# A change to a kernel

A Trainium2 kernel in raw Bass. Each change is traced through the code before it is run; then its result is given, and at the end why.

## The inputs

From the reference program:

~~~python
kernel_name = 'mk_hybrid_d1_jaxref_r8_e00b52'
~~~

The reference program's inputs, by name, type and shape:

~~~text
L0_attn_a_x: float32 [8, 512, 128]
L0_attn_a_w_qkv: float32 [3072, 128]
L0_attn_a_w_fproj: float32 [64, 32]
L0_attn_a_b_fproj: float32 [64]
L0_attn_a_w_out: float32 [128, 1024]
L0_attn_a_b_out: float32 [128]
L0_attn_b_wq: float32 [128, 128]
L0_attn_b_bq: float32 [128]
L0_attn_b_wk: float32 [128, 128]
L0_attn_b_bk: float32 [128]
L0_attn_b_wv: float32 [128, 128]
L0_attn_b_bv: float32 [128]
L0_attn_b_wo: float32 [128, 128]
L0_attn_b_bo: float32 [128]
L0_ffn_w1: float32 [512, 128]
L0_ffn_b1: float32 [512]
L0_ffn_w2: float32 [128, 512]
L0_ffn_b2: float32 [128]
~~~

## The kernel

This version passes the check below. Parts that the changes do not touch are left out, as marked.

~~~python
from contextlib import ExitStack
import numpy as np
import concourse.bass as bass
from concourse import mybir
F32 = mybir.dt.float32
F16 = mybir.dt.float16
BF16 = mybir.dt.bfloat16
ALU = mybir.AluOpType
ACT = mybir.ActivationFunctionType
AX = mybir.AxisListType
P = 128
BATCH, SEQ, DIM = 8, 512, 128
TOKENS = BATCH * SEQ
TILES = TOKENS // P
BLOCK = 512
TPB = BLOCK // P
BLOCKS = TOKENS // BLOCK
EPS = 1e-5
WSCALE = 64.0
# ... lines 20 to 26 left out
B_HEADS, B_HEAD, CHUNK = 16, 8, 128
CHUNKS = SEQ // CHUNK
B_GROUPS = B_HEADS // 4
B_SCALE = float(B_HEAD) ** -0.5
HIDDEN = 512
HT = HIDDEN // P
def at_least(eng, sem, value):
    if not isinstance(value, int) or value > 0:
        eng.wait_ge(sem, value)
class Space:
    def __init__(self, nc, ctx, tag):
        self.nc, self.ctx, self.tag = nc, ctx, tag
    def sb(self, name, shape, dt):
        return self.ctx.enter_context(self.nc.sbuf_tensor(f"{self.tag}_{name}", shape, dt))
    def ps(self, name, shape):
        return self.ctx.enter_context(self.nc.psum_tensor(f"{self.tag}_{name}", shape, F32))
    def sem(self, name):
        return self.ctx.enter_context(self.nc.semaphore(f"{self.tag}_{name}"))
class Norm:
    def __init__(self, s, ident, minus_half, bank):
        self.ident, self.minus_half, self.bank = ident, minus_half, bank
# ... lines 48 to 58 left out
        self.normed_ready = s.sem("normed_ready")
        self.turned = s.sem("turned")
        self.hi_ready = s.sem("xt_hi_ready")
        self.xt_ready = s.sem("xt_ready")
# ... lines 63 to 79 left out
    def pool_rstd(self, pool, n):
        pool.wait_ge(self.moments_ready, n + 1)
        pool.tensor_tensor(self.rstd[:], self.var_eps[:], self.minus_half[:, 0:TPB],
                           ALU.pow).then_inc(self.rstd_ready, 1)
    def dve_apply(self, dve, n, x4):
        dve.wait_ge(self.rstd_ready, n + 1)
        for t in range(TPB):
            dve.tensor_scalar(self.normed[:, t, :], x4[:, t, :], self.mean[:, t:t + 1], self.rstd[:, t:t + 1],
                              ALU.subtract, ALU.mult).then_inc(self.normed_ready, 1)
    def pe_turn(self, pe, n):
        pe.wait_ge(self.normed_ready, TPB * n + TPB)
        for t in range(TPB):
            last = pe.transpose(self.bank[:, t * P:(t + 1) * P], self.normed[:, t, :], self.ident[:])
        last.then_inc(self.turned, 1)
    def act_hi(self, act, n, hi):
        act.wait_ge(self.turned, n + 1)
        act.activation(hi, self.bank[:], ACT.Copy).then_inc(self.hi_ready, 1)
    def dve_lo(self, dve, n, hi, lo):
        dve.wait_ge(self.hi_ready, n + 1)
        dve.tensor_tensor(lo, self.bank[:], hi, ALU.subtract).then_inc(self.xt_ready, 1)
# ... lines 100 to 103 left out
def prepare(nc, d, x_all, ident, minus_half, wa, wf, wb):
    SLICE = KINDS * A_INNER // BLOCKS
# ... lines 106 to 122 left out
        turn_bank = s.ps("turn_bank", [P, BLOCK])
        four_bank = s.ps("four_bank", [P, SEQ])
        alpha_bank = s.ps("alpha_bank", [P, SEQ])
        norm = Norm(s, ident, minus_half, turn_bank)
# ... lines 127 to 138 left out
        bias_added = s.sem("bias_added")
# ... lines 140 to 150 left out
        block = ctx.enter_context(nc.Block())
# ... lines 152 to 170 left out
            def x_block(n):
                return x_all[:, bass.ds(n * TPB, TPB), :]
# ... lines 173 to 195 left out
            dve.tensor_reduce(wf["alpha1"][:], w1_raw[:], AX.X, ALU.add,
                              apply_absolute_value=True).then_inc(alpha1_sum, 1)
            dve.wait_ge(masks_ready, 4)
            dve.scalar_tensor_tensor(out=wf["sign1"][:], in0=w1t_raw[:], scalar=0.0, in1=below[:, 0, :],
                                     op0=ALU.is_gt, op1=ALU.subtract).then_inc(done, 1)
# ... lines 201 to 204 left out
            dve.tensor_scalar(wf["alpha1"][:], wf["alpha1"][:], 1.0 / DIM, None, ALU.mult).then_inc(done, 1)
# ... lines 206 to 216 left out
            dve.tensor_tensor(wf["w2"][:], alpha_bank[:, 0:DIM].unsqueeze(1).to_broadcast([P, HT, DIM]), wf["w2"][:],
                              ALU.mult).then_inc(done, 1)
        @block.gpsimd
        def _(pool):
            def add_bias(n):
                pool.wait_ge(norm.normed_ready, TPB * n + TPB)
                x4 = x_all[:, bass.ds(n * TPB, TPB), :]
                pool.tensor_tensor(x4, x4, b_out[:].unsqueeze(1).to_broadcast([P, TPB, DIM]),
                                   ALU.add).then_inc(bias_added, 1)
# ... lines 226 to 267 left out
def attention_a(nc, x_all, ident, wa):
    xt_hi, xt_lo, w_hi, w_lo, wo, cos, sin, four = (
        wa[k] for k in ("xt_hi", "xt_lo", "w_hi", "w_lo", "wo", "cos", "sin", "four"))
    STEPS = BATCH * A_PAIRS
    UNITS = SEQ // P
    HQ = 2
    HEADCOLS = A_HEAD + 1
    with ExitStack() as ctx:
# ... lines 276 to 284 left out
        unit = s.sb("unit", [P, P], BF16)
        neg_max = s.sb("neg_max", [P, UNITS, HQ], BF16)
# ... lines 287 to 291 left out
        scores = s.ps("scores", [P, HQ, SEQ])
        turned = s.ps("turned", [P, 2, HQ, TPB, P])
        pv = s.ps("pv", [P, 2 * HQ, P])
# ... lines 295 to 306 left out
        scores_ready = s.sem("scores_ready")
# ... lines 308 to 310 left out
        exp_ready = s.sem("exp_ready")
# ... lines 312 to 322 left out
            def __init__(self, number, residue, batch):
                self.number, self.residue, self.batch = number, residue, batch
            def ahead(self, by):
                at = self.residue + by
                return Step(self.number + by, at % A_PAIRS, self.batch + at // A_PAIRS)
# ... lines 328 to 344 left out
        def run(eng, step):
            for n in range(-2, STEPS + 2):
                step(Step(n, n % A_PAIRS, n // A_PAIRS))
# ... lines 348 to 357 left out
        block = ctx.enter_context(nc.Block())
# ... lines 359 to 609 left out
        def _(dve):
# ... lines 611 to 617 left out
            def maxima(g, u):
                n = 4 * g.number + u
                dve.wait_ge(scores_ready, n + 1)
                if not g.first():
                    dve.wait_ge(turned_ready, n - 3)
                dve.tensor_reduce(neg_max[:, u, :], scores[:], AX.X, ALU.max, negate=True).then_inc(max_ready, 1)
# ... lines 624 to 630 left out
            def normalise(g, half):
                n = 2 * g.number + half
                dve.wait_ge(pv_ready, 2 * n + 2)
                dve.reciprocal(inv_sum[:], pv[:, :, A_HEAD]).then_inc(inv_ready, 1)
# ... lines 635 to 639 left out
            def add_out(g):
                dve.wait_ge(sum_ready, g.quad() + 1)
                x4 = x_all[:, bass.ds(g.batch * TPB, TPB), :].rearrange("p t c -> p (t c)")
                dve.tensor_tensor(x4, side[:], x4, ALU.add).then_inc(x_added, 1)
            def step(g):
                last, nxt, later = g.ahead(-1), g.ahead(1), g.ahead(2)
                if g.at(-2):
                    dve.memset(v_hi[:], 1.0).then_inc(ones_set, 1)
                    dve.tensor_copy(unit[:], ident[:]).then_inc(unit_set, 1)
# ... lines 649 to 663 left out
                if nxt.there():
                    maxima(nxt, 0)
                if g.there():
                    probs_lo(g, 2)
                if nxt.there():
                    maxima(nxt, 1)
                if last.there() and last.residue % 4 == 3:
                    add_out(last)
# ... lines 672 to 807 stand in the diff
    HQ = 2
    ROWS = 32
    INTER = B_HEADS * CHUNKS
# ... lines 811 to 816 stand in the diff
        apart = s.sb("apart", [P, TPB], F32)
        squares = s.sb("squares", [P, TPB], F32)
        var_eps = s.sb("var_eps", [P, TPB], F32)
        rstd = s.sb("rstd", [P, TPB], F32)
        shift = s.sb("shift", [P, TPB], F32)
        normed = s.sb("normed", [P, TPB, DIM], F32)
        xt_hi = s.sb("xt_hi", [P, SEQ], F16)
        xt_lo = s.sb("xt_lo", [P, SEQ], F16)
# ... lines 825 to 828 left out
        q_stack = s.sb("q_stack", [P, 2, B_GROUPS, SEQ], F16)
        k_stack = s.sb("k_stack", [P, 2, B_GROUPS, SEQ], F16)
        v_dense = s.sb("v_dense", [P, CHUNKS, DIM], F32)
        v_cols = s.sb("v_cols", [P, 2, CHUNKS, B_HEADS, ROWS], F32)
# ... lines 833 to 841 left out
        vmo_hi = s.sb("vmo_hi", [P, 2, DIM], F16)
        vmo_lo = s.sb("vmo_lo", [P, 2, DIM], F16)
        causal = s.sb("causal", [P, CHUNKS, B_HEADS, CHUNKS], BF16)
        unit = s.sb("unit", [P, P], BF16)
        one_rows = s.sb("one_rows", [P, SEQ], F16)
        mean_col = s.sb("mean_col", [P, 1], F32)
        v_scale = s.sb("v_scale", [P, 1], F32)
# ... lines 849 to 853 left out
        inter_probs = s.sb("inter_probs", [P, CHUNKS + 1, INTER], F32)
        at_hi = s.sb("at_hi", [P, 2, SEQ], F16)
        at_lo = s.sb("at_lo", [P, 2, SEQ], F16)
        neg_max = s.sb("neg_max", [P, 2, UH], BF16)
        probs_t = s.sb("probs_t", [P, 2, HQ, B_GROUPS, CHUNK], F32)
        heads_t = s.sb("heads_t", [P, 2, 4, CHUNK], F32)
        inv_sum = s.sb("inv_sum", [P, B_GROUPS, 4], F32)
# ... lines 861 to 870 stand in the diff
        vm_out = small[0:INTER, 128:128 + DIM]
        tables_set = s.sem("tables_set")
        stacks_zero = s.sem("stacks_zero")
        columns_zero = s.sem("columns_zero")
        rows_zero = s.sem("rows_zero")
        columns_set = s.sem("columns_set")
# ... lines 877 to 881 left out
        normed_ready = s.sem("normed_ready")
        xt_ready = s.sem("xt_ready")
# ... lines 884 to 915 left out
        scores_ready = s.sem("scores_ready")
        max_ready = s.sem("max_ready")
        turned_ready = s.sem("turned_ready")
        exp_ready = s.sem("exp_ready")
        pv_ready = s.sem("pv_ready")
        pv_copied = s.sem("pv_copied")
        back_ready = s.sem("back_ready")
        inv_ready = s.sem("inv_ready")
        back_taken = s.sem("back_taken")
        ot_ready = s.sem("ot_ready")
        ot_hi_ready = s.sem("ot_hi_ready")
        ot_split = s.sem("ot_split")
        op_ready = s.sem("op_ready")
        out_added = s.sem("out_added")
        def is_last(b, steps=1):
# ... lines 931 to 941 stand in the diff
            return x_all[:, bass.ds(n * TPB, TPB), :]
        def chunk(c):
            return slice(c * CHUNK, (c + 1) * CHUNK)
        def unit_heads(u):
            return [2 * (u % 2) + i for i in range(HQ)]
        block = ctx.enter_context(nc.Block())
        @block.tensor
        def _(pe):
            def turn_x(n):
                pe.wait_ge(normed_ready, TPB * n + TPB)
                at_least(pe, at_split, n)
                for t in range(TPB):
                    mm = pe.transpose(side[:, chunk(t)], normed[:, t, :], ident[:])
                mm.then_inc(xt_ready, 1)
# ... lines 956 to 959 left out
            def project_k(n):
                pe.wait_ge(xt_split, n + 1)
                project(1, k_ready)
            def project_q(n):
                pe.wait_ge(k_summed, n + 1)
                project(0, q_ready)
            def project_v(n):
# ... lines 967 to 973 left out
                mm.then_inc(v_ready, 1)
# ... lines 975 to 981 left out
            def means_out(n):
                pe.wait_ge(vm_own, 2 * n + 2)
                three_products(pe, vm_out, vm_own_hi[:].rearrange("p h c -> p (h c)"),
                               vm_own_lo[:].rearrange("p h c -> p (h c)"), w["o_hi"][:],
                               w["o_lo"][:]).then_inc(vmo_ready, 1)
# ... lines 987 to 1008 left out
            def stacks_ready(b):
                pe.wait_ge(k_stacked, MOVES * b + MOVES)
                pe.wait_ge(q_stacked, MOVES * b + MOVES)
            def score(par, u, i, g):
                c, r = u // 2, unit_heads(u)[i]
                rows = slice(ROWS * r, ROWS * r + ROWS)
                return pe.matmul(scores[:, i, g, :], q_stack[rows, par, g, chunk(c)], k_stack[rows, par, g, chunk(c)],
                                 start=True, stop=True)
# ... lines 1017 to 1021 left out
            def both_scores(b, par, u):
# ... lines 1023 to 1033 left out
                for g in range(B_GROUPS):
                    for i in range(HQ):
                        mm = turned_score(par, u, i, g)
                    if g == B_GROUPS - 1:
                        mm.then_inc(turned_ready, 1)
                    if more:
                        for i in range(HQ):
                            mm = score(next_par, next_u, i, g)
                        if g == B_GROUPS - 1:
                            mm.then_inc(scores_ready, 1)
            def values(b, par, u):
# ... lines 1045 to 1047 left out
                pe.wait_ge(exp_ready, UNITS * b + u + 1)
                if u % 2 == 0:
                    at_least(pe, pv_copied, CHUNKS * b + c)
                for i, r in enumerate(unit_heads(u)):
                    for g in range(B_GROUPS):
                        mm = pe.matmul(pv[ROWS * g:ROWS * g + ROWS, r, :], v_cols[:, par, c, 4 * g + r, :],
                                       probs_t[:, u % 2, i, g, :], start=True, stop=True)
# ... lines 1055 to 1060 stand in the diff
                mm.then_inc(back_ready, 1)
            def turn_out(p, par):
                pe.wait_ge(back_taken, CHUNKS * p + CHUNKS)
                if is_last(p, 2):
                    pe.wait_ge(at_split, SEQS)
                    pe.wait_ge(out_added, p)
                else:
                    pe.wait_ge(q_split, p + 3)
                for c in range(CHUNKS):
                    mm = pe.transpose(side[:, chunk(c)], heads_out[:, par, c, :], ident[:])
                mm.then_inc(ot_ready, 1)
            def project_out(p, par):
# ... lines 1073 to 1077 left out
                for c in range(CHUNKS):
# ... lines 1079 to 1082 left out
                    mm = three_products(pe, to, ot_hi[:, chunk(c)], ot_lo[:, chunk(c)], w["o_hi"][:], w["o_lo"][:],
                                        first=False)
                mm.then_inc(op_ready, 1)
            def step(b, par):
                nxt, n, p = 1 - par, b + 1, b - 1
                for u in range(UNITS):
# ... lines 1089 to 1110 left out
                    elif not is_first(b):
                        values(p, nxt, UNITS - 1)
                    if u == 1 and not is_first(b):
                        turn_back(p, 3)
                    if u % 2 == 1 and u > 1:
# ... lines 1116 to 1144 stand in the diff
                act.wait_ge(shift_ready, n + 1)
                at_least(act, xt_ready, n)
                x4 = x_block(n)
                for t in range(TPB):
                    act.activation(normed[:, t, :], x4[:, t, :], ACT.Identity, bias=shift[:, t:t + 1],
                                   scale=rstd[:, t:t + 1]).then_inc(normed_ready, 1)
            def x_hi(n):
                act.wait_ge(xt_ready, n + 1)
                at_least(act, v_ready, n)
                act.activation(xt_hi[:], side[:], ACT.Copy).then_inc(xt_hi_ready, 1)
            def key_hi(n):
                act.wait_ge(k_ready, n + 1)
                at_least(act, k_stacked, MOVES * n)
                act.activation(k_hi[:], side[:], ACT.Copy, scale=1.0 / WSCALE).then_inc(k_hi_ready, 1)
            def query_hi(n):
                act.wait_ge(q_ready, n + 1)
                at_least(act, q_stacked, MOVES * n)
                at_least(act, si_ready, n)
                act.activation(q_hi[:], side[:], ACT.Copy, scale=Q_SCALE).then_inc(q_hi_ready, 1)
            def move_query(n, par, g):
                rows = B_HEAD * 4
                act.wait_ge(q_hi_ready, n + 1)
                at_least(act, turned_ready, UNITS * (n - 1))
                for c in (0, 1):
                    act.dma_start(q_stack[c:P:4, par, g, :], q_hi[g * rows:(g + 1) * rows, :]).then_inc(q_stacked, 16)
            def value_dense(n):
                act.wait_ge(v_ready, n + 1)
                at_least(act, v_columns, n)
                at_least(act, vm_ready, n)
                act.activation(v_dense[:].rearrange("p c f -> p (c f)"), side[:],
                               ACT.Copy).then_inc(v_copied, 1)
            def inter_exps(n):
                act.wait_ge(si_taken, n + 1)
                at_least(act, inter_probs_ready, n)
                act.activation(inter_exp[:], inter[:], ACT.Exp).then_inc(inter_exp_ready, 1)
            def means_hi(n, par):
                act.wait_ge(vmo_ready, n + 1)
                at_least(act, op_ready, n - 1)
                act.activation(vmo_hi[0:INTER, par, :], vm_out, ACT.Copy).then_inc(vmo_hi_ready, 1)
            def inter_hi(n, par):
                act.wait_ge(at_ready, n + 1)
                at_least(act, op_ready, n - 1)
                act.activation(at_hi[:, par, :], side[:], ACT.Copy).then_inc(at_hi_ready, 1)
# ... lines 1188 to 1198 stand in the diff
                act.activation(ot_hi[:], side[:], ACT.Copy).then_inc(ot_hi_ready, 1)
            def step(b, par):
                nxt, n, p = 1 - par, b + 1, b - 1
                for u in range(UNITS):
                    exps(b, u)
                    if not is_last(b):
# ... lines 1205 to 1216 left out
                        if u == 7:
                            means_hi(n, nxt)
                            inter_hi(n, nxt)
                    if u == 3 and not is_first(b):
                        out_hi(p)
                    if u == 0 and not is_first(b):
                        copy_heads(p, 3)
                    if u % 2 == 0 and u > 0:
# ... lines 1225 to 1248 stand in the diff
                rows = B_HEAD * 4
                for g in range(B_GROUPS):
                    for c in copies:
                        sp.dma_start(to[c:P:4, par, g, :], src[g * rows:(g + 1) * rows, :]).then_inc(done, 16)
            def stack(n, par):
                at_least(sp, turned_ready, UNITS * (n - 1))
                sp.wait_ge(k_hi_ready, n + 1)
                move(k_stack, par, (0, 2), k_hi, k_stacked)
                sp.wait_ge(k_split, n + 1)
                move(k_stack, par, (1,), k_lo, k_stacked)
                sp.wait_ge(q_split, n + 1)
                move(q_stack, par, (2,), q_lo, q_stacked)
# ... lines 1261 to 1266 stand in the diff
                pool.wait_ge(moments_ready, n + 1)
                at_least(pool, normed_ready, TPB * n)
                pool.tensor_tensor(rstd[:], var_eps[:], minus_half[:, 0:TPB], ALU.pow).then_inc(rstd_ready, 1)
                pool.wait_ge(rstd_ready, n + 1)
                pool.tensor_tensor(shift[:], neg_mean[:], rstd[:], ALU.mult).then_inc(shift_ready, 1)
# ... lines 1272 to 1278 left out
            def key_means(n):
                own(n, km_hi, km_lo, km_own_hi, km_own_lo, km_split, si_ready, km_own)
            def value_means(n):
                own(n, vm_hi, vm_lo, vm_own_hi, vm_own_lo, vm_split, vmo_ready, vm_own)
            def value_columns(n, par):
# ... lines 1284 to 1289 left out
            def inter_normalise(n):
# ... lines 1291 to 1296 left out
            def step(b, par):
                n = b + 1
                if not is_last(b):
                    key_means(n)
                    if not is_last(b, 2):
                        row_scale(b + 2)
# ... lines 1303 to 1318 stand in the diff
                half = DIM // 2
                x4 = x_block(n)
                at_least(dve, shift_ready, n)
                for t in range(TPB):
                    dve.bn_stats(stats[:, t, :], x4[:, t, :]).then_inc(stats_ready, 1)
                dve.wait_ge(stats_ready, TPB * n + TPB)
                dve.tensor_tensor(neg_mean[:], stats[:, :, 1], stats[:, :, 4], ALU.add).then_inc(moment_steps, 1)
                dve.tensor_tensor(apart[:], stats[:, :, 1], stats[:, :, 4], ALU.subtract).then_inc(moment_steps, 1)
                dve.tensor_tensor(squares[:], stats[:, :, 2], stats[:, :, 5], ALU.add).then_inc(moment_steps, 1)
# ... lines 1328 to 1332 left out
                dve.tensor_tensor(squares[:], squares[:], apart[:], ALU.add).then_inc(moment_steps, 1)
                dve.wait_ge(moment_steps, 6 * n + 6)
                dve.tensor_scalar(var_eps[:], squares[:], 1.0 / DIM, EPS, ALU.mult, ALU.add).then_inc(moments_ready, 1)
            def x_lo(n):
                dve.wait_ge(xt_hi_ready, n + 1)
                dve.tensor_tensor(xt_lo[:], side[:], xt_hi[:], ALU.subtract).then_inc(xt_split, 1)
            def key_lo(n):
# ... lines 1340 to 1342 left out
                dve.tensor_reduce(km_sum[:], side[:].rearrange("p (c t) -> p c t", c=CHUNKS), AX.X,
                                  ALU.add).then_inc(k_summed, 1)
            def key_means(n):
                dve.wait_ge(k_summed, n + 1)
                at_least(dve, km_own, 2 * n)
                dve.tensor_scalar(km_hi[:], km_sum[:], 1.0 / (WSCALE * CHUNK), None, ALU.mult).then_inc(km_split, 1)
# ... lines 1349 to 1351 left out
            def query_lo(n):
                dve.wait_ge(q_hi_ready, n + 1)
                dve.scalar_tensor_tensor(out=q_lo[:], in0=side[:], scalar=Q_SCALE, in1=q_hi[:], op0=ALU.mult,
                                         op1=ALU.subtract).then_inc(q_split, 1)
            def inter_shift(n):
# ... lines 1357 to 1359 left out
                dve.tensor_reduce(inter_max[:], quads(side[:, 0:CHUNKS * INTER]), AX.X, ALU.max).then_inc(si_max, 1)
# ... lines 1361 to 1364 left out
            def inter_sums(n):
                dve.wait_ge(inter_exp_ready, n + 1)
                dve.tensor_reduce(inter_sum[:], inter_exp[:].rearrange("p (i j) -> p i j", j=CHUNKS), AX.X,
                                  ALU.add).then_inc(inter_summed, 1)
# ... lines 1369 to 1371 left out
            def value_means(n):
# ... lines 1373 to 1377 left out
            def means_lo(n, par):
                dve.wait_ge(vmo_hi_ready, n + 1)
                dve.tensor_tensor(vmo_lo[0:INTER, par, :], vm_out, vmo_hi[0:INTER, par, :], ALU.subtract).then_inc(vmo_split, 1)
            def inter_lo(n, par):
                dve.wait_ge(at_hi_ready, n + 1)
                dve.tensor_tensor(at_lo[:, par, :], side[:], at_hi[:, par, :],
                                  ALU.subtract).then_inc(at_split, 1)
# ... lines 1385 to 1391 stand in the diff
                dve.reciprocal(inv_sum[:], back[:, :, :, B_HEAD].rearrange("p r g -> p g r")).then_inc(inv_ready, 1)
                dve.wait_ge(inv_ready, CHUNKS * b + c + 1)
                dve.tensor_tensor(heads_out[:, par, c, :].rearrange("p (g r e) -> p g r e", g=B_GROUPS, r=4),
                                  back[:, :, :, 0:B_HEAD].rearrange("p r g e -> p g r e"),
                                  inv_sum[:].unsqueeze(3).to_broadcast([P, B_GROUPS, 4, B_HEAD]),
                                  ALU.mult).then_inc(back_taken, 1)
# ... lines 1398 to 1400 left out
            def add_out(p):
                dve.wait_ge(op_ready, p + 1)
                x4 = x_block(p)
                dve.scalar_tensor_tensor(out=x4, in0=side[:].rearrange("p (t f) -> p t f", t=TPB),
                                         scalar=1.0 / WSCALE, in1=x4, op0=ALU.mult, op1=ALU.add).then_inc(out_added, 1)
            def step(b, par):
                nxt, n, p = 1 - par, b + 1, b - 1
                for u in range(UNITS):
# ... lines 1409 to 1430 left out
                    if u == 3 and not is_first(b):
                        out_lo(p)
                    if u == 5 and not is_last(b):
                        value_means(n)
                    if u == 6 and not is_first(b):
                        add_out(p)
# ... lines 1437 to 1475 stand in the diff
        x_all = s.sb("x_all", [P, TILES, DIM], F32)
        ident = s.sb("ident", [P, P], F32)
        minus_half = s.sb("minus_half", [P, TPB], F32)
        wf = {"sign1": s.sb("sign1", [P, HIDDEN], F16), "w2": s.sb("w2", [P, HT, DIM], F32),
              "alpha1": s.sb("alpha1", [P, HT], F32),
              "b1": s.sb("b1", [P, HT], F32), "b2": s.sb("b2", [P, DIM], F32)}
        wb = {f"{k}_{half}": s.sb(f"{k}_{half}", [P, DIM], F16) for k in "qkvo" for half in ("hi", "lo")}
        wb["bias_rows"] = s.sb("bias_rows", [P, 4, DIM], F16)
        wb["own_rows"] = s.sb("own_rows", [P, B_HEADS], F16)
        with ExitStack() as keep:
            a = Space(nc, keep, "aw")
            wa = {"xt_hi": a.sb("xt_hi", [P, TOKENS], F16), "xt_lo": a.sb("xt_lo", [P, TOKENS], F16),
                  "w_hi": a.sb("w_hi", [P, KINDS, A_INNER], F16), "w_lo": a.sb("w_lo", [P, KINDS, A_INNER], F16),
                  "wo": a.sb("wo", [P, A_PAIRS, DIM], F32),
                  "cos": a.sb("cos", [P, 2, SEQ], F32), "sin": a.sb("sin", [P, 2, SEQ], F32),
# ... lines 1491 to 1499 stand in the diff
    d["x"] = f["attn_a_x"].reshape(TILES, P, DIM).transpose(1, 0, 2)
    wq, wk, wv = f["attn_a_w_qkv"].reshape(3, A_HEADS, A_HEAD, DIM)
    kinds = [wq, wk, wv]
    d["w_a"] = np.stack([w.reshape(A_INNER, DIM).T for w in kinds], axis=1)
# ... lines 1504 to 1519 left out
    w1, w2 = f["ffn_w1"], f["ffn_w2"]
# ... lines 1521 to 1543 left out
~~~

## The check

Each version is built for the chip and then run in the instruction-level simulator with its race detector on. The run must end, and the outputs must be finite and agree with the reference within bounds. A version can fail by a data race, a semaphore race, a deadlock, NaN or inf, wrong values, a read of memory that it has not written, or a refusal by the build. The simulator fills memory that was never written with NaN and refuses most reads of bytes that still belong to an earlier tile. The race detector takes semaphore waits and drains, with what follows from them, as order. Queue order serves between TensorE's matmuls and transposes, except in the row-tile case below; on another engine it does not order a compute instruction's write after an earlier compute instruction's read, whatever the distance. It also counts as data races, when nothing orders them, two engines on one PSUM bank and 32-partition quadrant, reads included; two matmuls from different row tiles of one tiling mode into one bank and quadrant; and two Pool instructions in which different Q7 cores both read or both write the same 16 partitions, the cores being counted from each operand's start partition. A wait on an engine's compute instruction covers its earlier compute instructions. Most reads of SBUF or PSUM bytes last written under another tensor's name are refused, padding included.

## Change 1, to the kernel above

~~~diff
--- before.py
+++ after.py
@@ -672,136 +672,107 @@
                 if g.there():
                     normalise(g, 0)
             run(dve, step)
-def feed_forward(nc, x_all, ident, minus_half, w, tag, out=None):
-    with ExitStack() as ctx:
+class FeedForward:
+    def __init__(self, nc, ctx, x_all, ident, minus_half, w, tag, banks):
         s = Space(nc, ctx, tag)
-        xt_hi = s.sb("xt_hi", [P, 2, BLOCK], F16)
-        xt_lo = s.sb("xt_lo", [P, 2, BLOCK], F16)
-        hidden = s.sb("hidden", [P, 2, HT, BLOCK], F32)
-        turn_bank = s.ps("turn_bank", [P, BLOCK])
-        up = s.ps("up", [P, HT, BLOCK])
-        down = s.ps("down", [P, TPB, DIM])
-        norm = Norm(s, ident, minus_half, turn_bank)
-        up_ready = s.sem("up_ready")
-        gelu_ready = s.sem("gelu_ready")
-        down_ready = s.sem("down_ready")
-        bias_added = s.sem("bias_added")
-        summed = s.sem("summed")
-        def x_block(n):
-            if isinstance(n, int):
-                return x_all[:, n * TPB:(n + 1) * TPB, :]
-            return x_all[:, bass.ds(n * TPB, TPB), :]
-        def steps(eng, step):
-            with eng.Fori(0, BLOCKS // 2 - 2) as i:
-                step(2 * i, 0)
-                step(2 * i + 1, 1)
-            for n in range(BLOCKS - 4, BLOCKS):
-                step(n, n % 2)
-        def has(n):
-            return not isinstance(n, int) or n < BLOCKS
-        stored = s.sem("stored")
-        block = ctx.enter_context(nc.Block())
-        if out is not None:
-            @block.sync
-            def _(sp):
-                with sp.Fori(0, BLOCKS) as n:
-                    at = bass.ds(n * TPB, TPB)
-                    sp.wait_ge(summed, n + 2)
-                    sp.dma_start(out[:, at, :], x_all[:, at, :]).then_inc(stored, 16)
-                sp.wait_ge(stored, 16 * BLOCKS)
-        @block.tensor
-        def _(pe):
-            def expand(n, par):
-                pe.wait_ge(norm.xt_ready, n + 1)
-                for j in range(HT):
-                    if not (isinstance(n, int) and n == 0):
-                        pe.wait_ge(gelu_ready, HT * n - HT + j + 1)
-                    hid = slice(j * P, (j + 1) * P)
-                    pe.matmul(up[:, j, :], w["sign1"][:, hid], xt_hi[:, par, :], start=True, stop=False)
-                    pe.matmul(up[:, j, :], w["sign1"][:, hid], xt_lo[:, par, :], start=False,
-                              stop=True).then_inc(up_ready, 1)
-            def contract(n, par):
-                pe.wait_ge(gelu_ready, HT * n + HT)
-                pe.wait_ge(summed, n + 1)
-                for t in range(TPB):
-                    tok = slice(t * P, (t + 1) * P)
-                    for j in range(HT):
-                        mm = pe.matmul(down[:, t, :], hidden[:, par, j, tok], w["w2"][:, j, :], start=(j == 0),
-                                       stop=(j == HT - 1))
-                mm.then_inc(down_ready, 1)
-            def step(n, par):
-                if has(n + 1):
-                    expand(n + 1, 1 - par)
-                if has(n + 2):
-                    norm.pe_turn(pe, n + 2)
-                contract(n, par)
-            pe.sem_inc(down_ready, 1)
-            norm.pe_turn(pe, 0)
-            expand(0, 0)
-            norm.pe_turn(pe, 1)
-            steps(pe, step)
-        @block.scalar
-        def _(act):
-            def gelu(n, par, j):
-                act.wait_ge(up_ready, HT * n + j + 1)
-                act.activation(hidden[:, par, j, :], up[:, j, :], ACT.Gelu, bias=w["b1"][:, j:j + 1],
-                               scale=w["alpha1"][:, j:j + 1]).then_inc(gelu_ready, 1)
-            def activate(n, par):
-                at_least(act, down_ready, n)
-                for j in range(HT):
-                    gelu(n, par, j)
-            def step(n, par):
-                if has(n + 1):
-                    activate(n + 1, 1 - par)
-                if has(n + 2):
-                    norm.act_hi(act, n + 2, xt_hi[:, par, :])
-            norm.act_hi(act, 0, xt_hi[:, 0, :])
-            norm.act_hi(act, 1, xt_hi[:, 1, :])
-            activate(0, 0)
-            steps(act, step)
-        @block.gpsimd
-        def _(pool):
-            def add_bias(n):
-                pool.wait_ge(norm.normed_ready, TPB * n + TPB)
-                x4 = x_block(n)
-                pool.tensor_tensor(x4, x4, w["b2"][:].unsqueeze(1).to_broadcast([P, TPB, DIM]),
-                                   ALU.add).then_inc(bias_added, 1)
-            def step(n, par):
-                if has(n + 3):
-                    add_bias(n + 3)
-                if has(n + 4):
-                    norm.pool_rstd(pool, n + 4)
-            for n in range(4):
-                norm.pool_rstd(pool, n)
-                if n < 3:
-                    add_bias(n)
-            steps(pool, step)
-        @block.vector
-        def _(dve):
-            def combine(n):
-                x4 = x_block(n)
-                dve.wait_ge(bias_added, n + 1)
-                dve.wait_ge(down_ready, n + 2)
-                dve.tensor_tensor(x4, x4, down[:], ALU.add).then_inc(summed, 1)
-            def lower(n, par):
-                norm.dve_lo(dve, n, xt_hi[:, par, :], xt_lo[:, par, :])
-            def step(n, par):
-                if has(n + 2):
-                    lower(n + 2, par)
-                if has(n + 3):
-                    norm.dve_apply(dve, n + 3, x_block(n + 3))
-                if has(n + 4):
-                    norm.dve_moments(dve, n + 4, x_block(n + 4))
-                combine(n)
-            dve.sem_inc(summed, 1)
-            norm.dve_moments(dve, 0, x_block(0))
-            for n in range(3):
-                norm.dve_apply(dve, n, x_block(n))
-                norm.dve_moments(dve, n + 1, x_block(n + 1))
-                if n < 2:
-                    lower(n, n)
-            steps(dve, step)
-def attention_b(nc, x_all, ident, minus_half, w):
+        self.x_all, self.w = x_all, w
+        self.xt_hi = s.sb("xt_hi", [P, 2, BLOCK], F16)
+        self.xt_lo = s.sb("xt_lo", [P, 2, BLOCK], F16)
+        self.hidden = s.sb("hidden", [P, 2, HT, BLOCK], F32)
+        self.up = banks[:, 0:HT, :]
+        self.down = banks[:, HT + 1, :].rearrange("p (t c) -> p t c", t=TPB)
+        self.norm = Norm(s, ident, minus_half, banks[:, HT, :])
+        self.up_ready = s.sem("up_ready")
+        self.gelu_ready = s.sem("gelu_ready")
+        self.down_ready = s.sem("down_ready")
+        self.bias_added = s.sem("bias_added")
+        self.summed = s.sem("summed")
+        self.stored = s.sem("stored")
+    def x_block(self, n):
+        return self.x_all[:, n * TPB:(n + 1) * TPB, :]
+    def sp_store(self, sp, out):
+        for n in range(BLOCKS):
+            sp.wait_ge(self.summed, n + 1)
+            sp.dma_start(out[:, n * TPB:(n + 1) * TPB, :], self.x_block(n)).then_inc(self.stored, 16)
+        sp.wait_ge(self.stored, 16 * BLOCKS)
+    def pe_turn(self, pe, n):
+        self.norm.pe_turn(pe, n)
+    def pe_expand(self, pe, n):
+        pe.wait_ge(self.norm.xt_ready, n + 1)
+        for j in range(HT):
+            if n > 0:
+                pe.wait_ge(self.gelu_ready, HT * n - HT + j + 1)
+            hid = slice(j * P, (j + 1) * P)
+            pe.matmul(self.up[:, j, :], self.w["sign1"][:, hid], self.xt_hi[:, n % 2, :], start=True, stop=False)
+            pe.matmul(self.up[:, j, :], self.w["sign1"][:, hid], self.xt_lo[:, n % 2, :], start=False,
+                      stop=True).then_inc(self.up_ready, 1)
+    def pe_contract(self, pe, n):
+        pe.wait_ge(self.gelu_ready, HT * n + HT)
+        at_least(pe, self.summed, n)
+        for t in range(TPB):
+            tok = slice(t * P, (t + 1) * P)
+            for j in range(HT):
+                mm = pe.matmul(self.down[:, t, :], self.hidden[:, n % 2, j, tok], self.w["w2"][:, j, :],
+                               start=(j == 0), stop=(j == HT - 1))
+        mm.then_inc(self.down_ready, 1)
+    def pe_step(self, pe, n):
+        if n + 1 < BLOCKS:
+            self.pe_expand(pe, n + 1)
+        if n + 2 < BLOCKS:
+            self.pe_turn(pe, n + 2)
+        self.pe_contract(pe, n)
+    def act_hi(self, act, n):
+        self.norm.act_hi(act, n, self.xt_hi[:, n % 2, :])
+    def act_gelu(self, act, n):
+        at_least(act, self.down_ready, n - 1)
+        for j in range(HT):
+            act.wait_ge(self.up_ready, HT * n + j + 1)
+            act.activation(self.hidden[:, n % 2, j, :], self.up[:, j, :], ACT.Gelu, bias=self.w["b1"][:, j:j + 1],
+                           scale=self.w["alpha1"][:, j:j + 1]).then_inc(self.gelu_ready, 1)
+    def act_step(self, act, n):
+        if n + 1 < BLOCKS:
+            self.act_gelu(act, n + 1)
+        if n + 2 < BLOCKS:
+            self.act_hi(act, n + 2)
+    def pool_rstd(self, pool, n):
+        self.norm.pool_rstd(pool, n)
+    def pool_bias(self, pool, n):
+        pool.wait_ge(self.norm.normed_ready, TPB * n + TPB)
+        x4 = self.x_block(n)
+        pool.tensor_tensor(x4, x4, self.w["b2"][:].unsqueeze(1).to_broadcast([P, TPB, DIM]),
+                           ALU.add).then_inc(self.bias_added, 1)
+    def pool_ahead(self, pool):
+        for n in range(4):
+            self.pool_rstd(pool, n)
+            if n < 3:
+                self.pool_bias(pool, n)
+    def pool_step(self, pool, n):
+        if n + 3 < BLOCKS:
+            self.pool_bias(pool, n + 3)
+        if n + 4 < BLOCKS:
+            self.pool_rstd(pool, n + 4)
+    def dve_moments(self, dve, n):
+        self.norm.dve_moments(dve, n, self.x_block(n))
+    def dve_apply(self, dve, n):
+        self.norm.dve_apply(dve, n, self.x_block(n))
+    def dve_lo(self, dve, n):
+        self.norm.dve_lo(dve, n, self.xt_hi[:, n % 2, :], self.xt_lo[:, n % 2, :])
+    def dve_sum(self, dve, n):
+        x4 = self.x_block(n)
+        dve.wait_ge(self.bias_added, n + 1)
+        dve.wait_ge(self.down_ready, n + 1)
+        dve.tensor_tensor(x4, x4, self.down, ALU.add).then_inc(self.summed, 1)
+    def dve_step(self, dve, n, x_ready=None):
+        if n + 2 < BLOCKS:
+            self.dve_lo(dve, n + 2)
+        if n + 3 < BLOCKS:
+            self.dve_apply(dve, n + 3)
+        if n + 4 < BLOCKS:
+            if x_ready is not None:
+                dve.wait_ge(x_ready, n + 5)
+            self.dve_moments(dve, n + 4)
+        self.dve_sum(dve, n)
+def after_first_attention(nc, x_all, ident, minus_half, w, wf, out):
     SEQS = BATCH
     UNITS = 2 * CHUNKS
     UH = B_HEADS // 2
@@ -811,6 +782,9 @@
     MOVES = 3 * B_GROUPS * 16
     Q_SCALE = B_SCALE / WSCALE
     with ExitStack() as ctx:
+        banks = Space(nc, ctx, "fb").ps("banks", [P, HT + 2, BLOCK])
+        f1 = FeedForward(nc, ctx, x_all, ident, minus_half, wf, "f1", banks)
+        f2 = FeedForward(nc, ctx, x_all, ident, minus_half, wf, "f2", banks)
         s = Space(nc, ctx, "b")
         stats = s.sb("stats", [P, TPB, 6], F32)
         neg_mean = s.sb("neg_mean", [P, TPB], F32)
@@ -861,10 +835,10 @@
         heads_out = s.sb("heads_out", [P, 2, CHUNKS, DIM], F32)
         ot_hi = s.sb("ot_hi", [P, SEQ], F16)
         ot_lo = s.sb("ot_lo", [P, SEQ], F16)
-        scores = s.ps("scores", [P, HQ, B_GROUPS, CHUNK])
-        turned = s.ps("turned", [P, HQ, B_GROUPS, CHUNK])
-        pv = s.ps("pv", [P, 4, CHUNK])
-        back = s.ps("back", [P, 4, B_GROUPS, ROWS])
+        scores = banks[:, 0:HQ, :].rearrange("p i (g k) -> p i g k", g=B_GROUPS)
+        turned = banks[:, HQ:2 * HQ, :].rearrange("p i (g k) -> p i g k", g=B_GROUPS)
+        pv = banks[:, HT, :].rearrange("p (r k) -> p r k", r=4)
+        back = banks[:, HT + 1, :].rearrange("p (r g e) -> p r g e", r=4, g=B_GROUPS)
         side = s.ps("side", [P, SEQ])
         small = s.ps("small", [P, SEQ])
         v_means = small[:, 0:CHUNKS]
@@ -931,11 +905,6 @@
             return isinstance(b, int) and b >= SEQS - steps
         def is_first(b):
             return isinstance(b, int) and b == 0
-        def run(eng, ahead, step, tail):
-            ahead()
-            for b in range(SEQS):
-                step(b, b % 2)
-            tail()
         def x_block(n):
             if isinstance(n, int):
                 return x_all[:, n * TPB:(n + 1) * TPB, :]
@@ -1055,6 +1024,8 @@
                 mm.then_inc(pv_ready, 1)
             def turn_back(b, c):
                 pe.wait_ge(pv_copied, CHUNKS * b + c + 1)
+                if is_first(b) and c == 0:
+                    pe.wait_ge(f1.summed, BLOCKS)
                 at_least(pe, back_taken, CHUNKS * b + c)
                 for r in range(4):
                     mm = pe.transpose(back[:, r, :, :].rearrange("p g e -> p (g e)"), heads_t[:, c % 2, r, :], ident[:])
@@ -1116,29 +1087,48 @@
                         turn_back(b, u // 2 - 1)
                     if u == 6 and not is_last(b):
                         means_out(n)
-            def ahead():
-                turn_x(0)
-                pe.wait_ge(tables_set, 4)
-                project_k(0)
-                project_q(0)
-                project_v(0)
-                pe.wait_ge(tables_set, 7)
-                inter_scores(0)
-                value_means(0)
-                means_out(0)
-                stacks_ready(0)
-                for g in range(B_GROUPS):
-                    for i in range(HQ):
-                        mm = score(0, 0, i, g)
-                mm.then_inc(scores_ready, 1)
-                turn_inter(0)
-            def tail():
-                p, par = SEQS - 1, (SEQS - 1) % 2
+            def first_feed_forward():
+                f1.pe_turn(pe, 0)
+                f1.pe_expand(pe, 0)
+                f1.pe_turn(pe, 1)
+                for n in range(BLOCKS):
+                    f1.pe_step(pe, n)
+                    if n == 2:
+                        turn_x(0)
+                    if n == 3:
+                        pe.wait_ge(tables_set, 4)
+                        project_k(0)
+                    if n == 4:
+                        project_q(0)
+                    if n == 5:
+                        project_v(0)
+                    if n == 6:
+                        pe.wait_ge(tables_set, 7)
+                        inter_scores(0)
+                        value_means(0)
+            def second_feed_forward(p, par):
                 values(p, par, UNITS - 1)
+                pe.wait_ge(pv_copied, SEQS * CHUNKS)
+                f2.pe_turn(pe, 0)
                 turn_back(p, 3)
+                f2.pe_expand(pe, 0)
                 turn_out(p, par)
+                f2.pe_turn(pe, 1)
                 project_out(p, par)
-            run(pe, ahead, step, tail)
+                pe.wait_ge(back_taken, SEQS * CHUNKS)
+                for n in range(BLOCKS):
+                    f2.pe_step(pe, n)
+            first_feed_forward()
+            means_out(0)
+            stacks_ready(0)
+            for g in range(B_GROUPS):
+                for i in range(HQ):
+                    mm = score(0, 0, i, g)
+            mm.then_inc(scores_ready, 1)
+            turn_inter(0)
+            for b in range(SEQS):
+                step(b, b % 2)
+            second_feed_forward(SEQS - 1, (SEQS - 1) % 2)
         @block.scalar
         def _(act):
             def normalised(n):
@@ -1188,11 +1178,11 @@
             def exps(b, u):
                 act.wait_ge(turned_ready, UNITS * b + u + 1)
                 at_least(act, pv_ready, UNITS * b + u - 1)
-                act.activation(probs_t[:, u % 2, :, :, :], turned[:], ACT.Exp).then_inc(exp_ready, 1)
+                act.activation(probs_t[:, u % 2, :, :, :], turned, ACT.Exp).then_inc(exp_ready, 1)
             def copy_heads(b, c):
                 act.wait_ge(pv_ready, UNITS * b + 2 * c + 2)
                 at_least(act, back_ready, CHUNKS * b + c - 1)
-                act.activation(heads_t[:, c % 2, :, :], pv[:], ACT.Copy).then_inc(pv_copied, 1)
+                act.activation(heads_t[:, c % 2, :, :], pv, ACT.Copy).then_inc(pv_copied, 1)
             def out_hi(p):
                 act.wait_ge(ot_ready, p + 1)
                 at_least(act, op_ready, p)
@@ -1225,24 +1215,43 @@
                         copy_heads(b, u // 2 - 1)
                     if u == 7 and not is_last(b, 2):
                         normalised(b + 2)
-            def ahead():
-                normalised(0)
-                x_hi(0)
-                key_hi(0)
-                query_hi(0)
-                act.wait_ge(stacks_zero, 2)
-                for g in range(B_GROUPS):
-                    move_query(0, 0, g)
-                value_dense(0)
-                normalised(1)
-                inter_exps(0)
-                act.wait_ge(rows_zero, 2)
-                means_hi(0, 0)
-                inter_hi(0, 0)
-            def tail():
-                copy_heads(SEQS - 1, 3)
-                out_hi(SEQS - 1)
-            run(act, ahead, step, tail)
+            def first_feed_forward():
+                f1.act_hi(act, 0)
+                f1.act_hi(act, 1)
+                f1.act_gelu(act, 0)
+                for n in range(BLOCKS):
+                    f1.act_step(act, n)
+                    if n == 1:
+                        normalised(0)
+                    if n == 2:
+                        x_hi(0)
+                    if n == 3:
+                        key_hi(0)
+                    if n == 4:
+                        query_hi(0)
+                        act.wait_ge(stacks_zero, 2)
+                        for g in range(B_GROUPS):
+                            move_query(0, 0, g)
+                    if n == 5:
+                        value_dense(0)
+                        normalised(1)
+                    if n == 6:
+                        inter_exps(0)
+            def second_feed_forward(p):
+                copy_heads(p, 3)
+                f2.act_hi(act, 0)
+                out_hi(p)
+                f2.act_hi(act, 1)
+                f2.act_gelu(act, 0)
+                for n in range(BLOCKS):
+                    f2.act_step(act, n)
+            first_feed_forward()
+            act.wait_ge(rows_zero, 2)
+            means_hi(0, 0)
+            inter_hi(0, 0)
+            for b in range(SEQS):
+                step(b, b % 2)
+            second_feed_forward(SEQS - 1)
         @block.sync
         def _(sp):
             def move(to, par, copies, src, done):
@@ -1261,6 +1270,7 @@
             sp.wait_ge(stacks_zero, 2)
             for n in range(SEQS):
                 stack(n, n % 2)
+            f2.sp_store(sp, out)
         @block.gpsimd
         def _(pool):
             def row_scale(n):
@@ -1303,16 +1313,31 @@
                     value_columns(n, 1 - par)
                     value_means(n)
                     inter_normalise(n)
-            def ahead():
-                row_scale(0)
-                pool.memset(k_stack[:], 0.0).then_inc(stacks_zero, 1)
-                key_means(0)
-                row_scale(1)
-                pool.wait_ge(columns_set, 2)
-                value_columns(0, 0)
-                value_means(0)
-                inter_normalise(0)
-            run(pool, ahead, step, lambda: None)
+            def first_feed_forward():
+                f1.pool_ahead(pool)
+                for n in range(BLOCKS):
+                    f1.pool_step(pool, n)
+                    if n == 0:
+                        pool.memset(k_stack[:], 0.0).then_inc(stacks_zero, 1)
+                    if n == 1:
+                        row_scale(0)
+                    if n == 3:
+                        key_means(0)
+                    if n == 4:
+                        row_scale(1)
+                    if n == 5:
+                        pool.wait_ge(columns_set, 2)
+                        value_columns(0, 0)
+            def second_feed_forward():
+                f2.pool_ahead(pool)
+                for n in range(BLOCKS):
+                    f2.pool_step(pool, n)
+            first_feed_forward()
+            value_means(0)
+            inter_normalise(0)
+            for b in range(SEQS):
+                step(b, b % 2)
+            second_feed_forward()
         @block.vector
         def _(dve):
             def moments(n):
@@ -1385,7 +1410,7 @@
             def maxima(b, u):
                 dve.wait_ge(scores_ready, UNITS * b + u + 1)
                 at_least(dve, turned_ready, UNITS * b + u - 1)
-                dve.tensor_reduce(neg_max[:, u % 2, :], scores[:].rearrange("p i g k -> p (i g) k"), AX.X, ALU.max,
+                dve.tensor_reduce(neg_max[:, u % 2, :], scores.rearrange("p i g k -> p (i g) k"), AX.X, ALU.max,
                                   negate=True).then_inc(max_ready, 1)
             def normalise(b, par, c):
                 dve.wait_ge(back_ready, CHUNKS * b + c + 1)
@@ -1437,39 +1462,71 @@
                     if u == 7 and not is_last(b):
                         means_lo(n, nxt)
                         inter_lo(n, nxt)
-            def ahead():
-                moments(0)
-                dve.tensor_copy(unit[:], ident[:]).then_inc(tables_set, 1)
-                dve.memset(one_rows[:], 1.0).then_inc(tables_set, 1)
-                dve.memset(mean_col[:], 1.0 / (WSCALE * CHUNK)).then_inc(tables_set, 1)
-                dve.memset(v_scale[:], 1.0 / WSCALE).then_inc(columns_set, 1)
-                dve.memset(q_stack[:], 0.0).then_inc(stacks_zero, 1)
-                dve.memset(v_cols[:], 0.0).then_inc(columns_zero, 1)
-                dve.memset(causal[:], 0.0).then_inc(columns_zero, 1)
-                dve.memset(vmo_hi[:], 0.0).then_inc(rows_zero, 1)
-                dve.memset(vmo_lo[:], 0.0).then_inc(rows_zero, 1)
-                dve.memset(inter_probs[:, CHUNKS, :], 0.0).then_inc(tables_set, 1)
-                x_lo(0)
-                key_lo(0)
-                key_means(0)
-                query_lo(0)
-                dve.wait_ge(columns_zero, 2)
-                dve.memset(v_cols[:, :, :, :, B_HEAD:B_HEAD + 1], 1.0).then_inc(columns_set, 1)
-                for c in range(CHUNKS - 1):
-                    dve.memset(causal[:, c, :, c + 1:CHUNKS], -1e30).then_inc(tables_set, 1)
-                inter_shift(0)
-                value_means(0)
-                moments(1)
-                inter_sums(0)
-                dve.wait_ge(rows_zero, 2)
-                means_lo(0, 0)
-                inter_lo(0, 0)
-                maxima(0, 0)
-            def tail():
+            def first_feed_forward():
+                f1.dve_moments(dve, 0)
+                for n in range(3):
+                    f1.dve_apply(dve, n)
+                    f1.dve_moments(dve, n + 1)
+                    if n < 2:
+                        f1.dve_lo(dve, n)
+                for n in range(BLOCKS):
+                    f1.dve_step(dve, n)
+                    if n == 0:
+                        dve.wait_ge(f1.summed, 1)
+                        moments(0)
+                        dve.memset(one_rows[:], 1.0).then_inc(tables_set, 1)
+                        dve.tensor_copy(unit[:], ident[:]).then_inc(tables_set, 1)
+                        dve.memset(mean_col[:], 1.0 / (WSCALE * CHUNK)).then_inc(tables_set, 1)
+                        dve.memset(v_scale[:], 1.0 / WSCALE).then_inc(columns_set, 1)
+                    if n == 1:
+                        dve.memset(q_stack[:], 0.0).then_inc(stacks_zero, 1)
+                        dve.memset(inter_probs[:, CHUNKS, :], 0.0).then_inc(tables_set, 1)
+                    if n == 2:
+                        x_lo(0)
+                        dve.memset(causal[:], 0.0).then_inc(columns_zero, 1)
+                        dve.memset(vmo_hi[:], 0.0).then_inc(rows_zero, 1)
+                        dve.memset(vmo_lo[:], 0.0).then_inc(rows_zero, 1)
+                    if n == 3:
+                        key_lo(0)
+                        key_means(0)
+                        dve.wait_ge(f1.summed, 2)
+                        moments(1)
+                    if n == 4:
+                        query_lo(0)
+                        dve.memset(v_cols[:], 0.0).then_inc(columns_zero, 1)
+                        dve.wait_ge(columns_zero, 2)
+                        dve.memset(v_cols[:, :, :, :, B_HEAD:B_HEAD + 1], 1.0).then_inc(columns_set, 1)
+                    if n == 5:
+                        for c in range(CHUNKS - 1):
+                            dve.memset(causal[:, c, :, c + 1:CHUNKS], -1e30).then_inc(tables_set, 1)
+                    if n == 6:
+                        inter_shift(0)
+                        value_means(0)
+            def second_feed_forward():
+                f2.dve_moments(dve, 0)
+                f2.dve_apply(dve, 0)
+                f2.dve_moments(dve, 1)
                 normalise(SEQS - 1, (SEQS - 1) % 2, 3)
+                f2.dve_lo(dve, 0)
+                f2.dve_apply(dve, 1)
                 out_lo(SEQS - 1)
+                f2.dve_moments(dve, 2)
+                f2.dve_lo(dve, 1)
+                f2.dve_apply(dve, 2)
                 add_out(SEQS - 1)
-            run(dve, ahead, step, tail)
+                f2.dve_moments(dve, 3)
+                for n in range(BLOCKS):
+                    f2.dve_step(dve, n, out_added)
+            first_feed_forward()
+            inter_sums(0)
+            dve.wait_ge(rows_zero, 2)
+            means_lo(0, 0)
+            inter_lo(0, 0)
+            maxima(0, 0)
+            for b in range(SEQS):
+                step(b, b % 2)
+            dve.wait_ge(out_added, 4)
+            second_feed_forward()
 def program(nc, d, out):
     with ExitStack() as ctx:
         s = Space(nc, ctx, "m")
@@ -1491,9 +1548,7 @@
                   "four": a.sb("four", [P, 2, SEQ], F32)}
             prepare(nc, d, x_all, ident, minus_half, wa, wf, wb)
             attention_a(nc, x_all, ident, wa)
-        feed_forward(nc, x_all, ident, minus_half, wf, "f1")
-        attention_b(nc, x_all, ident, minus_half, wb)
-        feed_forward(nc, x_all, ident, minus_half, wf, "f2", out)
+        after_first_attention(nc, x_all, ident, minus_half, wb, wf, out)
 def layouts(a):
     f = {k[3:]: np.ascontiguousarray(v) for k, v in a.items()}
     d = {}
~~~

### Trace

1. Hunks in order.
 - 672: `feed_forward` becomes class `FeedForward`. Tile indices are plain integers, the initial `sem_inc` on `down_ready` and `summed` is gone, and `up`, `down` and the norm bank are views of a shared `banks`.
 - 811: `banks` [P, 6, 512] in PSUM; `f1` and `f2` are built beside the attention.
 - 861: `scores` takes banks 0-1, `turned` 2-3, `pv` 4, `back` 5; `side` and `small` stay separate.
 - 931: `run` is removed.
 - 1055: `turn_back` gains a wait on `f1.summed`.
 - 1116, 1225, 1303, 1437: `ahead` and `tail` are woven into f1 and f2 on PE, Act, Pool and DVE.
 - 1188, 1385: `[:]` dropped on views.
 - 1261: SP stores after the stacks.
 - 1491: one call replaces three.

2. Space. PSUM: 6 + 1 + 1 = 8 banks, exactly full. In SBUF each feed-forward has `hidden` 16384 bytes, `xt_hi` and `xt_lo` 4096, and `normed` about 2048, so roughly 23 KiB, twice 46. Program tensors are about 24 KiB. Attention has `v_cols` 16 KiB, the two stacks 16, `probs_t` 8 and many smaller ones, near 70 in all. The sum is near 140 KiB of about 208. The few unseen tensors cannot close a 60 KiB gap at their neighbours' shapes.

3. Are the views legal? `banks[:, HT, :]` is [P,512], and `self.bank[:, t*P:(t+1)*P]` slices it. `turned` is [P,2,4,128], matching `probs_t[:, u % 2, :, :, :]`. `back` splits 512 as 4x4x32. Each matmul output stays inside one bank. The call passes `wb, wf, out` to `w, wf, out`, in order.

4. Counts after the `sem_inc` removal. Before, contract(n) waited `summed >= n+1` with one extra; now it is `at_least(pe, self.summed, n)`. For n=0 there is no wait, n=1 needs sum(0), n=7 needs seven sums. `act_gelu` waits `down_ready >= n-1`: block 2 overwrites `hidden[0]`, last read by contract(0), value 1. `dve_sum` waits n+1, and so does the store. All agree.

5. Buffers inside one feed-forward. PE runs turn(0), expand(0), turn(1), then expand(n+1), turn(n+2), contract(n). turn(n+2) overwrites bank 4 after expand(n+1) waited `xt_ready >= n+2`, which is after lo(n+1) read it. act_hi(2) overwrites `xt_hi[0]` after turn(2), which follows expand(1) and therefore expand(0). DVE keeps lo before the next apply, so `normed` is free. The body of `dve_moments` is left out; its call order relative to apply is unchanged.

6. f1 giving banks to attention. Could score(0,0) write banks 0-1 under a GELU read? contract(7) waits `gelu_ready >= 32`, so banks 0-3 are free. Bank 4 was last read by lo(7), and expand(7) waited `xt_ready >= 8`. Bank 5 was last read by sum(7). The first writer of `back` is turn_back(0,0), where `pe.wait_ge(f1.summed, BLOCKS)` requires all eight. `is_first(b)` holds since b is the integer 0.

7. Does the woven f1 deadlock?
 - n=0: DVE sum(0), then moments(0) after `f1.summed >= 1`.
 - n=1: Pool bias(4) and rstd(5) need DVE step 1, which needs act_hi(3) in Act's step 1. Then row_scale(0), then Act normalised(0). Act posts act_hi(3) before normalised, so no cycle.
 - n=2: PE turn_x(0) after step 2, Act x_hi(0), DVE x_lo(0). Each comes after that engine's own step 2.
 - n=3: `tables_set >= 4` is three at n=0 plus `inter_probs` at n=1. project_k, key_hi and key_lo chain, then DVE key_means and Pool key_means. moments(1) waits `shift_ready >= 1`, posted at Pool n=1.
 - n=4: project_q, query_hi, query_lo. `stacks_zero` 2 comes from Pool n=0 and DVE n=1. Pool row_scale(1) needs moments(1) from DVE n=3.
 - n=5: Act value_dense precedes normalised(1); Pool needs `columns_set` 2, from DVE n=0 and n=4.
 - n=6: `tables_set` 7 was reached at DVE n=5. PE inter_scores and value_means, DVE inter_shift and value_means, Act inter_exps. contract(7) needs sum(6), issued before inter_shift.
 Some waits inside project_v, inter_scores and PE value_means are left out; nothing printed points forward.

8. After f1: Pool value_means(0) feeds PE means_out(0). DVE inter_sums(0) feeds Pool inter_normalise, then PE turn_inter(0), Act inter_hi, DVE inter_lo. Act means_hi comes from means_out before DVE means_lo. No loop.

9. Does attention read finished x? moments(0) and moments(1) have explicit `f1.summed` waits of 1 and 2. For blocks 2-6 DVE order alone is not enough, but contract(7) waited `summed >= 7` and sum(7) waits `down_ready >= 8`, which gives the order. For block 7, turn_back(0,0) waits 8 and DVE normalise in batch 0 waits `back_ready`, long before moments(7).

10. Zeroing. `causal` and `v_cols` zeros are both covered by `dve.wait_ge(columns_zero, 2)` at n=4, before the ones and the -1e30 writes at n=5. The swapped `unit` and `one_rows` still sit inside the first four. Pool writes `v_cols` only after `columns_set` 2. Each of these counters with a threshold below its total (`tables_set` at 4) is raised by DVE alone, in order, so no other increment can satisfy it.

11. Attention giving banks to f2. f2.turn(0) writes bank 4 after `pv_copied >= 32`, the last copy_heads. f2.expand(0) writes banks 0-3: values(7, 7) waited `exp_ready >= 64`, so `turned` has been read. For `scores`, the last maxima must precede the turned scores that consume `neg_max`; that wait is on a left-out line that the change does not touch. f2.contract(0) writes bank 5 after `back_taken >= 32`.

12. f2 for deadlock. DVE moments(0), apply(0) (Pool rstd), moments(1), normalise. PE turn(0) needs only apply(0), then turn_back posts `back_ready`. lo(0) needs act_hi(0), behind copy_heads(7,3), which needs values only. expand(0) needs lo(0). turn_out needs `back_taken` 32 and `out_added` 7, already present. apply(1) precedes out_lo, so turn(1) can run; out_hi precedes act_hi(1) and needs turn_out, which precedes turn(1). out_lo, then project_out, then add_out(7). lo(1) needs act_hi(1), already reachable. Step 0: expand(1) after lo(1), turn(2) after apply(2), act_hi(2), lo(2). It drains.

13. f2 reading x. `dve.wait_ge(out_added, 4)` covers blocks 0-3. In steps, n+4=4 waits 5 and n+4=7 waits 8, after add_out(7). Pool bias waits for f2's `normed_ready`, which follows both reads of the block. The store waits for `summed`; SP reaches it after its last stack, which depends on nothing in f2.

14. Weighing. No fault found. The riskiest new access is `back` in bank 5 over f1's `down`, closed by `pe.wait_ge(f1.summed, BLOCKS)`; next is DVE reading x block 7, closed by the same wait through `back_ready`. Residual doubt lies in left-out waits. The forecast is a pass.

Verdict before the run: it passes the check (chance of passing: 85 in 100).

### Result

The version passed the check. It also gave the right result on a Trainium2 chip.

## Why change 1 passed

A near version failed with a data race:

~~~text
RaceCondition: Single-core race (core 0)
WRITE(f2_normed) without proper synchronization with prior op READ(f2_normed) which is PE instruction #18562, but this WRITE is only synchronized with PE instructions through #18553.
Prior Instruction I-28830 :  PE Matmult wait:S[f2_normed_ready]>=4 out=[dt.float32@fb_banks_set+2048:[[3072, 128], [1, 128]]] in=[dt.float32@m_ident_set:[[128, 128], [1, 128]], dt.float32@f2_normed_set:[[512, 128], [1, 128]]] start_tensor_calc=True stop_tensor_calc=True is_transpose=True tile_size=(128, 128) tile_position=(0, 0) 
[cut]
~~~

From that version to this one:

~~~diff
--- before.py
+++ after.py
@@ -1505,12 +1505,15 @@
             def second_feed_forward():
                 f2.dve_moments(dve, 0)
-                for n in range(3):
-                    f2.dve_apply(dve, n)
-                    f2.dve_moments(dve, n + 1)
+                f2.dve_apply(dve, 0)
+                f2.dve_moments(dve, 1)
                 normalise(SEQS - 1, (SEQS - 1) % 2, 3)
                 f2.dve_lo(dve, 0)
+                f2.dve_apply(dve, 1)
                 out_lo(SEQS - 1)
+                f2.dve_moments(dve, 2)
                 f2.dve_lo(dve, 1)
+                f2.dve_apply(dve, 2)
                 add_out(SEQS - 1)
+                f2.dve_moments(dve, 3)
                 for n in range(BLOCKS):
                     f2.dve_step(dve, n, out_added)
~~~

Each `FeedForward` has one `normed` tensor that every block reuses. `dve_apply` writes it and the PE transposes in `pe_turn` read it. `dve_apply` waits only for `rstd_ready`, which says nothing about PE. The protection is the call order on DVE: `f2.dve_lo(dve, 0)` stands before `f2.dve_apply(dve, 1)`. `dve_lo` waits `hi_ready >= 1`. `act_hi` raises that after `turned >= 1`, which the last transpose of the block raises, and a wait on an engine's compute instruction covers its earlier compute instructions. So the four transposes of block 0 have read `normed` before block 1 is written. `f2.dve_lo(dve, 1)` before `f2.dve_apply(dve, 2)` does the same, and the first `dve_step` runs lo(2) before apply(3). The f1 prologue interleaves them likewise.

The near version ran apply 0, 1 and 2 in one loop before any `dve_lo`. Its message names a write of `f2_normed` against a PE transpose with `f2_normed_ready>=4`, writing at `fb_banks_set+2048`, the start of bank 4. That is the first transpose of block 0. The message does not print the writer; it is likely `dve_apply(dve, 1)`. The deciding rule comes from the check's statement and the message: a write after another engine's read needs a semaphore path.

The trace in hindsight. Step 5 decided it with "DVE keeps lo before the next apply, so `normed` is free". That holds in both prologues and in `dve_step`, though step 5 did not walk the f2 prologue; step 12 listed its order for liveness only.

Step 12 has two false statements. "PE turn(0) needs only apply(0)": PE first waits `pv_copied >= 32`. "copy_heads(7,3), which needs values only": it also waits `back_ready >= 30`, from 4*7+3-1. Neither makes a cycle, because turn_back(7,1) was issued earlier.

Steps 5, 7 and 11 leaned on left-out lines: the body of `dve_moments`, PE waits, and the wait on `neg_max`. Step 2 estimated unseen tensors. The pass settles these for the simulator; on the chip the result was right.

To carry over. When a prologue that fills a single-buffered tensor is interleaved by hand with other work, check before each rewrite that the writing engine has already passed a wait that follows the other engine's last read; the wait for the input data, here `rstd_ready`, need not give this, and here does not.
